# A change to a kernel

A Trainium2 kernel in raw Bass. Each change is traced through the code before it is run; then its result is given, and at the end why.

## The inputs

The reference program's inputs, by name, type and shape:

~~~text
x: float32 [32, 128, 128]
ctx_768: float32 [32, 128, 96]
L0_xattn_ln1_g: float32 [128]
L0_xattn_ln1_b: float32 [128]
L0_xattn_Wq1: float32 [128, 1024]
L0_xattn_Wk1: float32 [128, 1024]
L0_xattn_Wv1: float32 [128, 1024]
L0_xattn_Wo1: float32 [1024, 128]
L0_xattn_bo1: float32 [128]
L0_xattn_ln2_g: float32 [128]
L0_xattn_ln2_b: float32 [128]
L0_xattn_Wq2: float32 [128, 1024]
L0_xattn_Wk2: float32 [96, 1024]
L0_xattn_Wv2: float32 [96, 1024]
L0_xattn_Wo2: float32 [1024, 128]
L0_xattn_bo2: float32 [128]
L0_xattn_ln3_g: float32 [128]
L0_xattn_ln3_b: float32 [128]
L0_xattn_Wp: float32 [128, 1024]
L0_xattn_bp: float32 [1024]
L0_xattn_Wf2: float32 [512, 128]
L0_xattn_bf2: float32 [128]
L1_xattn_Wq: float32 [128, 128]
L1_xattn_bq: float32 [128]
L1_xattn_Wk: float32 [96, 128]
L1_xattn_bk: float32 [128]
L1_xattn_Wv: float32 [96, 128]
L1_xattn_bv: float32 [128]
L1_xattn_Wo: float32 [128, 128]
L1_xattn_bo: float32 [128]
L1_xattn_ln_g: float32 [128]
L1_xattn_ln_b: float32 [128]
L1_xattn_W1: float32 [128, 512]
L1_xattn_b1: float32 [512]
L1_xattn_W2: float32 [512, 128]
L1_xattn_b2: float32 [128]
L2_xattn_Wq: float32 [128, 1024]
L2_xattn_Wk: float32 [96, 1024]
L2_xattn_Wv: float32 [96, 1024]
L2_xattn_Wo: float32 [1024, 128]
L2_xattn_bo: float32 [128]
L2_xattn_gamma: float32 [128]
L2_xattn_beta: float32 [128]
L3_xattn_Wq: float32 [128, 128]
L3_xattn_Wk: float32 [128, 96]
L3_xattn_Wv: float32 [128, 96]
L3_xattn_Wo: float32 [128, 128]
L3_xattn_bo: float32 [128]
~~~

## The kernel

This version passes the check below. Parts that the changes do not touch are left out, as marked.

~~~python
from contextlib import ExitStack
import concourse.bass as bass
from concourse import mybir
FP32 = mybir.dt.float32
ALU = mybir.AluOpType
ACT = mybir.ActivationFunctionType
AX = mybir.AxisListType
BATCHES, TOKENS, DIM = 32, 128, 128
CTX = 96
HEADS = 16
WIDE = 64
NARROW = DIM // HEADS
# ... lines 13 to 16 left out
SLOT_HEADS = 8
# ... lines 18 to 20 left out
    def plus(self, k):
        return At(self.n + k, self.i)
    def times(self, per, k=0):
        if self.i is None:
            return per * self.n + k
        return self.i * per + (per * self.n + k)
# ... lines 27 to 29 left out
class Ring:
    BANKS = 4
    def __init__(self, order, steps, batches):
# ... lines 33 to 36 left out
        for _, _, engine in order:
            self.per_step[engine] += 1
        self.engine = {name: engine for name, _, engine in order}
        for step in steps:
            for name, lag, engine in order:
# ... lines 42 to 57 left out
def pipeline(engine, step, first, last, steady_first, steady_last, before_loop=lambda: None):
# ... lines 59 to 66 left out
    for t in range(steady_first + count, last + 1):
        step(At(t))
def build(nc, a, out):
    ctx = ExitStack()
    with ctx:
        def sb(name, shape):
            return ctx.enter_context(nc.sbuf_tensor(name, shape, FP32))
        def sem(name):
            return ctx.enter_context(nc.semaphore(name))
# ... lines 76 to 90 left out
        head_mask = sb("head_mask", [128, SLOT_HEADS])
# ... lines 92 to 176 left out
        with nc.sbuf_tensor("ctx_rows", [TOKENS, BATCHES, CTX], FP32) as ctx_rows:
            with nc.allow_non_contiguous_dma(reason="a few hundred bias elements, once"):
                attention(nc, "L0a", x, x, None, W["L0a", "q"], W["L0a", "k"], W["L0a", "v"], W["L0a", "o"],
                          ident, minus_half, eps, bias["L0a"], norm["ln1"], head=WIDE, kv_rows=DIM,
                          scale=WIDE ** -0.5, waits=[(loaded["x_early"], 16), (loaded["L0a_in"], 16 * 4)],
                          late_weights=(loaded["L0a"], L0A_LATE), late_x=(loaded["x"], X_LATE),
                          sync_program=later_loads)
            with ExitStack() as work:
                banks = work.enter_context(nc.psum_tensor("setup_banks", [128, 8, BANK], FP32))
                block = work.enter_context(nc.Block())
                @block.gpsimd
                def _(pool):
# ... lines 189 to 192 left out
                    for lo in (0, 64):
                        for base, sign in ((0, 1), (NARROW - 1, -1)):
                            pool.wait_ge(mask_ready, steps)
                            part = head_mask[lo:lo + 64, :]
                            nc.gpsimd.affine_select(out=part, in_=part, compare_op=ALU.is_ge, fill=0.0, base=base,
                                                    pattern=[[-NARROW * sign, SLOT_HEADS]],
# ... lines 199 to 202 left out
                def _(pe):
                    pe.wait_ge(loaded["ctx"], 16)
                    for n in range(BATCHES // 4):
                        if n >= 4:
                            pe.wait_ge(ctx_bank_copied, n - 3)
                        for k in range(4):
                            last = nc.tensor.transpose(banks[0:CTX, 4 + n % 4, 128 * k:128 * k + 128],
                                                       ctx_rows[:, 4 * n + k, :], ident[:, :])
                        last.then_inc(ctx_bank_full, 1)
# ... lines 212 to 234 left out
        attention(nc, "L0b", x, x, ctxT, W["L0b", "q"], W["L0b", "k"], W["L0b", "v"], W["L0b", "o"],
                  ident, minus_half, eps, bias["L0b"], norm["ln2"], head=WIDE, kv_rows=CTX, scale=WIDE ** -0.5,
# ... lines 237 to 239 left out
        with nc.sbuf_tensor("y", [TOKENS, BATCHES, DIM], FP32) as y:
            attention(nc, "L1", x, y, ctxT, W["L1", "q"], W["L1", "k"], W["L1", "v"], W["L1", "o"],
                      ident, minus_half, eps, bias["L1"], None, head=NARROW, kv_rows=CTX + 1, scale=NARROW ** -0.5,
                      waits=[(loaded["L1"], loads["L1"])], q_bias=bq, head_mask=head_mask)
            feed_forward(nc, "L1ff", x, y, w1, w2, b1, bias["L1ff"], norm["L1_ln"], ident, minus_half, eps, gated=False,
                         waits=[(loaded["L1"], loads["L1"])])
        attention(nc, "L2", x, x, ctxT, W["L2", "q"], W["L2", "k"], W["L2", "v"], W["L2", "o"],
                  ident, minus_half, eps, bias["L2"], norm["L2_ln"], head=WIDE, kv_rows=CTX, scale=1.0,
                  out_scale=WIDE ** -0.5, waits=[(loaded["L2"], loads["L2"])])
        attention(nc, "L3", x, x, ctxT, W["L3", "qT"], W["L3", "kT"], W["L3", "vT"], W["L3", "oT"],
                  ident, minus_half, eps, bias["L3"], None, head=NARROW, kv_rows=CTX, scale=NARROW ** -0.5,
                  waits=[(loaded["L3"], loads["L3"])], head_mask=head_mask, store=(out_dram, stored))
def attention(nc, layer, x, dst, ctxT, wq, wk, wv, wo, ident, minus_half, eps, bias_o, norm, *, head, kv_rows,
              scale, waits, q_bias=None, head_mask=None, out_scale=1.0, late_weights=None, late_x=None,
              sync_program=None, store=None):
    wide = head == WIDE
    residual = dst is x
    self_attention = ctxT is None
    if wide:
        order = [("Wo", -1, "dve"), ("T0", 0, "act"), ("T1", 0, "act"), ("q0", 2, "act"), ("k0", 2, "act"),
# ... lines 260 to 267 stand in the diff
    chunks = INNER // 128
    half_rows = 64
    last_v, last_pv = ("v1", "PV1") if wide else ("v0", "PV0")
    GROUP = 4
    QUAD = DIM // 4
    SKEW = QUAD + NARROW
    def here(at, lag):
        return 0 <= at.n + lag < BATCHES
    with ExitStack() as ctx:
        def sb(name, shape):
            return ctx.enter_context(nc.sbuf_tensor(f"{layer}_{name}", shape, FP32))
        def sem(name):
            return ctx.enter_context(nc.semaphore(f"{layer}_{name}"))
        rows_h = sb("rows_h", [TOKENS, DIM])
        hT = sb("hT", [DIM, 2, TOKENS])
        cT = None if self_attention else sb("cT", [kv_rows, 2, TOKENS])
        if wide:
            qT = sb("qT", [128, 2, chunks, TOKENS])
            kT = sb("kT", [128, 2, chunks, TOKENS])
            v = sb("v", [TOKENS, 2, INNER])
            oT = sb("oT", [128, chunks, TOKENS])
        else:
            qT = sb("qT", [128, 2, TOKENS])
            kT = sb("kT", [128, 2, TOKENS])
            k_apart = sb("k_apart", [128, 2, SLOT_HEADS, TOKENS])
            v = sb("v", [TOKENS, 2, 4, 4 * SKEW])
            oT = sb("oT", [128, 1, TOKENS])
            inv_wide = sb("inv_wide", [TOKENS, 2, HEADS, NARROW])
            invT = sb("invT", [128, TOKENS])
        probs = sb("probs", [TOKENS, 2, SLOT_HEADS, TOKENS])
        probsT = sb("probsT", [TOKENS, HEADS, TOKENS])
        x_bias = sb("x_bias", [TOKENS, 2, DIM]) if residual else None
        stats = sb("stats", [TOKENS, 2, 6])
        wait_carrier = sb("wait_carrier", [TOKENS, 1])
        moments = sb("moments", [TOKENS, 2, 2])
        var_eps = sb("var_eps", [TOKENS, 2, 1])
        rstd = sb("rstd", [TOKENS, 2, 1])
        row_max = sb("row_max", [TOKENS, 2, SLOT_HEADS])
        neg_max = sb("neg_max", [TOKENS, SLOT_HEADS])
        sums = sb("sums", [TOKENS, 2, 2, GROUP])
        inv_sum = sb("inv_sum", [TOKENS, 2, 2, GROUP])
        scores = ctx.enter_context(nc.psum_tensor(f"{layer}_scores", [TOKENS, 2, 2, GROUP, TOKENS], FP32))
        ring_banks = ctx.enter_context(nc.psum_tensor(f"{layer}_ring", [128, Ring.BANKS, BANK], FP32))
        filled = {"act": sem("ring_filled_act"), "dve": sem("ring_filled_dve")}
        emptied = {"act": sem("ring_emptied_act"), "dve": sem("ring_emptied_dve")}
        if norm is not None:
            stats_ready, moments_ready = sem("stats_ready"), sem("moments_ready")
            var_ready, rstd_ready = sem("var_ready"), sem("rstd_ready")
        rows_h_ready = sem("rows_h_ready")
        if not self_attention:
            cT_ready = sem("cT_ready")
        if residual:
            x_bias_ready = sem("x_bias_ready")
        scores_full = [sem("scores_full_0"), sem("scores_full_1")]
        max_ready = [sem("max_ready_0"), sem("max_ready_1")]
        neg_max_ready = sem("neg_max_ready")
        shifted = sem("shifted")
        exp_ready = [sem("exp_ready_0"), sem("exp_ready_1")]
        sum_ready = sem("sum_ready")
        inverted = [sem("inverted_0"), sem("inverted_1")]
        if wide:
            divided = sem("divided")
        else:
            v_cleared = sem("v_cleared")
            keys_apart = sem("keys_apart")
            inv_wide_ready = sem("inv_wide_ready")
        block = ctx.enter_context(nc.Block())
        def bank(name, at):
            return ring_banks[:, ring.bank(name, at), :]
        def await_filled(engine, name, at):
            engine.wait_ge(filled[ring.engine[name]], ring.count(name, at))
        def await_emptied(engine, name, at):
            engine.wait_ge(emptied[ring.engine[name]], ring.count(name, at))
        def steps(engine, step):
            def before_loop():
                if late_x:
                    engine.wait_ge(*late_x)
            pipeline(engine, step, first, last, steady_first, steady_last, before_loop)
        if sync_program is not None:
            block.sync(sync_program)
        @block.tensor
        def _(pe):
            for semaphore, value in waits:
                pe.wait_ge(semaphore, value)
            def start_fill(name, at):
                before = ring.before(name, at)
                if before:
                    pe.wait_ge(emptied[before[0]], before[1])
                return bank(name, at)
            def filled_by(instruction, name):
                instruction.then_inc(filled[ring.engine[name]], 1)
            def score(at, s):
                p = at.n % 2
                if wide:
                    await_emptied(pe, f"q{s}", at)
# ... lines 363 to 375 stand in the diff
                            to, q, k = scores[:, s, r, i, :], qT[part, p, c, :], kT[part, p, c, :]
                        else:
                            to, q = scores[:, s, r, :, :], qT[part, p, :]
                            k = k_apart[part, p, GROUP * s:GROUP * (s + 1), :]
                        last = nc.tensor.matmul(to, q, k, start=True, stop=True, tile_position=(half_rows * r, 0))
                last.then_inc(scores_full[s], 1)
            def transpose_probs(at, n):
                s, r = divmod(n, 2)
                if r == 0:
# ... lines 385 to 391 stand in the diff
                                               ident[:, :])
                filled_by(last, f"T{n}")
            def project_T(name, at, w, src, src_rows, n):
                to = start_fill(name, at)
                for c in range(4):
                    last = nc.tensor.matmul(to[:, TOKENS * c:TOKENS * (c + 1)],
                                            w[0:src_rows, BANK * n + 128 * c:BANK * n + 128 * (c + 1)],
                                            src, start=True, stop=True)
                filled_by(last, name)
            def await_kv_source(at):
                if not self_attention:
                    pe.wait_ge(cT_ready, at.times(1, 1))
            def kv_source(at):
                return (hT if self_attention else cT)[0:kv_rows, at.n % 2, :]
            def queries_keys(at, n):
                if n == 0:
                    await_emptied(pe, "hT", at)
                    await_kv_source(at)
                if wide:
                    project_T(f"q{n}", at, wq, hT[:, at.n % 2, :], DIM, n)
                    project_T(f"k{n}", at, wk, kv_source(at), kv_rows, n)
                else:
                    to = start_fill("qk", at)
                    nc.tensor.matmul(to[:, 0:TOKENS], wq[:, :], hT[:, at.n % 2, :], start=True, stop=True)
                    filled_by(nc.tensor.matmul(to[:, TOKENS:2 * TOKENS], wk[0:kv_rows, :], kv_source(at),
                                               start=True, stop=True), "qk")
            def values(at, n):
                if late_weights and at.n == 0 and n == 0:
                    pe.wait_ge(*late_weights)
                to = start_fill(f"v{n}", at)
                cols = BANK if wide else DIM
                filled_by(nc.tensor.matmul(to[:, 0:cols], kv_source(at), wv[0:kv_rows, cols * n:cols * (n + 1)],
                                           start=True, stop=True), f"v{n}")
            def weigh_wide(at, s):
                if s == 0:
                    await_emptied(pe, last_v, at)
                await_emptied(pe, f"T{2 * s + 1}", at)
                to = start_fill(f"PV{s}", at)
                for i in range(GROUP):
                    for r in range(2):
                        h = 2 * (GROUP * s + i) + r
                        last = nc.tensor.matmul(to[WIDE * r:WIDE * (r + 1), TOKENS * i:TOKENS * (i + 1)],
                                                v[:, at.n % 2, WIDE * h:WIDE * (h + 1)],
                                                probsT[:, SLOT_HEADS * s + GROUP * r + i, :],
                                                start=True, stop=True, tile_position=(0, WIDE * r))
                filled_by(last, f"PV{s}")
            def weigh_narrow(at):
                await_emptied(pe, last_v, at)
                await_emptied(pe, "T3", at)
                to = start_fill("PV0", at)
                for j in range(4):
                    for g in range(4):
                        r, s = divmod(g, 2)
                        last = nc.tensor.matmul(to[QUAD * g:QUAD * (g + 1), 0:TOKENS],
                                                v[:, at.n % 2, g, QUAD * j:QUAD * (j + 1)],
                                                probsT[:, SLOT_HEADS * s + GROUP * r + j, :],
                                                start=j == 0, stop=j == 3, tile_position=(0, QUAD * g))
                filled_by(last, "PV0")
            def transpose_inverses(at):
                pe.wait_ge(inv_wide_ready, at.times(1, 1))
                filled_by(nc.tensor.transpose(start_fill("iT", at)[:, 0:TOKENS],
                                              inv_wide[:, at.n % 2, :, :].rearrange("p h d -> p (h d)"),
                                              ident[:, :]), "iT")
            def transpose_h(at):
                pe.wait_ge(rows_h_ready, at.times(1, 1))
                filled_by(nc.tensor.transpose(start_fill("hT", at)[:, 0:TOKENS], rows_h[:, :], ident[:, :]), "hT")
            def project_out(at):
                await_emptied(pe, last_pv, at)
                to = start_fill("Wo", at)
                pieces = chunks if wide else 1
                for c in range(pieces):
                    w = wo[:, c, :] if wide else wo[:, :]
                    last = nc.tensor.matmul(to[:, 0:DIM], oT[:, c, :], w, start=c == 0, stop=c == pieces - 1)
                filled_by(last, "Wo")
# ... lines 466 to 477 stand in the diff
                if here(t, 1):
                    score(t.plus(1), 1)
                if here(t, 0):
                    transpose_probs(t, 2)
                    transpose_probs(t, 3)
                if wide and here(t, 2):
                    queries_keys(t.plus(2), 1)
                if here(t, 1):
                    values(t.plus(1), 0)
                    if wide:
                        values(t.plus(1), 1)
                if not wide and here(t, 0):
# ... lines 490 to 500 stand in the diff
            if not wide:
                act.wait_ge(v_cleared, 1)
            def copied(to, src):
                nc.scalar.activation(to, src, ACT.Copy).then_inc(emptied["act"], 1)
            def exponentiate_0(at, r):
                if r == 0:
                    act.wait_ge(neg_max_ready, at.times(1, 1))
                    if at.n >= 1:
                        act.wait_ge(inverted[0], at.times(1, 0))
                for i in range(GROUP):
# ... lines 511 to 518 stand in the diff
                                     scale=scale).then_inc(exp_ready[1], 1)
            def projections(at, n):
                p = at.n % 2
                if wide:
                    for name, to in ((f"q{n}", qT), (f"k{n}", kT)):
                        await_filled(act, name, at)
                        copied(to[:, p, 4 * n:4 * n + 4, :].rearrange("p c t -> p (c t)"), bank(name, at))
                else:
                    await_filled(act, "qk", at)
                    if at.n >= 2:
                        act.wait_ge(keys_apart, at.times(1, -1))
                    src = bank("qk", at)
                    if q_bias is None:
                        nc.scalar.activation(qT[:, p, :], src[:, 0:TOKENS], ACT.Copy)
                    else:
                        nc.scalar.activation(qT[:, p, :], src[:, 0:TOKENS], ACT.Identity, bias=q_bias[:, :])
                    copied(kT[:, p, :], src[:, TOKENS:2 * TOKENS])
            def values(at):
                if wide:
                    for n in range(2):
                        await_filled(act, f"v{n}", at)
                        copied(v[:, at.n % 2, BANK * n:BANK * (n + 1)], bank(f"v{n}", at))
                else:
                    await_filled(act, "v0", at)
                    copied(v[:, at.n % 2, :, :].rearrange("p g (j k) -> p g j k", k=SKEW)[:, :, :, 0:NARROW],
                           bank("v0", at)[:, 0:DIM].rearrange("p (g j d) -> p g j d", j=4, d=NARROW))
            def turned_probs(at, n):
# ... lines 546 to 565 stand in the diff
                    await_filled(act, "iT", t)
                    copied(invT[:, :], bank("iT", t)[:, 0:TOKENS])
                if here(t, 1):
                    exponentiate_1(t.plus(1))
            steps(act, step)
        @block.vector
        def _(dve):
            if not wide:
                nc.vector.memset(v[:, :, :, :], 0.0).then_inc(v_cleared, 1)
            for semaphore, value in waits:
                dve.wait_ge(semaphore, value)
            def statistics(at):
                p = at.n % 2
                nc.vector.bn_stats(stats[:, p, :], x[:, at.index, :]).then_inc(stats_ready, 1)
                dve.wait_ge(stats_ready, at.times(1, 1))
                nc.vector.memset(wait_carrier[:, :], 0.0)
                nc.vector.bn_aggr(moments[:, p, :], stats[:, p, :]).then_inc(moments_ready, 1)
            def normalise(at):
                p = at.n % 2
                dve.wait_ge(moments_ready, at.times(1, 1))
                dve.wait_ge(rstd_ready, at.times(1, 1))
                if at.n >= 1:
                    await_filled(dve, "hT", at.plus(-1))
                nc.vector.tensor_scalar(rows_h[:, :], x[:, at.index, :], moments[:, p, 0:1], rstd[:, p, :],
                                        ALU.subtract, ALU.mult).then_inc(rows_h_ready, 1)
            def slot(s):
                return scores[:, s, :, :, :].rearrange("p r i k -> p (r i) k")
            def row_maxima(at, s):
                dve.wait_ge(scores_full[s], at.times(1, 1))
                nc.vector.tensor_reduce(row_max[:, s, :], slot(s), AX.X, ALU.max).then_inc(max_ready[s], 1)
# ... lines 596 to 602 stand in the diff
                if at.n >= 1:
                    await_filled(dve, "T3", at.plus(-1))
                nc.vector.tensor_tensor(probs[:, 1, :, :], slot(1),
                                        row_max[:, 1, :].unsqueeze(2).to_broadcast([TOKENS, SLOT_HEADS, TOKENS]),
                                        ALU.subtract).then_inc(shifted, 1)
            def add_up(at):
                dve.wait_ge(exp_ready[1], at.times(1, 1))
                nc.vector.tensor_reduce(sums[:, :, 1, :], probs[:, 1, :, :].rearrange("p (r i) k -> p r i k", r=2),
# ... lines 611 to 617 stand in the diff
                    dve.wait_ge(divided, at.times(2, s - 1))
                nc.vector.reciprocal(inv_sum[:, :, s, :], sums[:, :, s, :]).then_inc(inverted[s], 1)
            def repeat_inverses(at):
                dve.wait_ge(inverted[1], at.times(1, 1))
                nc.vector.tensor_copy(inv_wide[:, at.n % 2, :, :],
                                      inv_sum[:, :, :, :].rearrange("p r s i -> p (r s i)").unsqueeze(2)
                                      .to_broadcast([TOKENS, HEADS, NARROW])).then_inc(inv_wide_ready, 1)
            def weighted_wide(at, s):
                await_filled(dve, f"PV{s}", at)
                nc.vector.tensor_copy(oT[:, GROUP * s:GROUP * (s + 1), :].rearrange("p c t -> p (c t)"),
                                      bank(f"PV{s}", at)).then_inc(emptied["dve"], 1)
            def weighted_narrow(at):
                await_emptied(dve, "iT", at)
                await_filled(dve, "PV0", at)
                nc.vector.tensor_tensor(oT[:, 0, :], bank("PV0", at)[:, 0:TOKENS], invT[:, :],
                                        ALU.mult).then_inc(emptied["dve"], 1)
            def turned_h(at):
                await_filled(dve, "hT", at)
                src = bank("hT", at)[:, 0:TOKENS]
                if norm is None:
                    nc.vector.tensor_copy(hT[:, at.n % 2, :], src).then_inc(emptied["dve"], 1)
                else:
                    nc.vector.tensor_scalar(hT[:, at.n % 2, :], src, norm[0][:, :], norm[1][:, :],
                                            ALU.mult, ALU.add).then_inc(emptied["dve"], 1)
            def finish(at):
                await_filled(dve, "Wo", at)
                if residual:
                    dve.wait_ge(x_bias_ready, at.times(1, 1))
                    plus = x_bias[:, at.n % 2, :]
                else:
                    plus = bias_o[:, :]
                src = bank("Wo", at)[:, 0:DIM]
                if out_scale == 1.0:
                    done = nc.vector.tensor_tensor(dst[:, at.index, :], src, plus, ALU.add)
                else:
                    done = nc.vector.scalar_tensor_tensor(dst[:, at.index, :], src, out_scale, plus,
                                                          ALU.mult, ALU.add)
                done.then_inc(emptied["dve"], 1)
            def step(t):
# ... lines 657 to 669 stand in the diff
                    weighted_wide(t, 0)
                if norm is not None and here(t, 3):
                    normalise(t.plus(3))
                if here(t, 1):
                    row_maxima(t.plus(1), 1)
# ... lines 675 to 685 stand in the diff
        @block.gpsimd
        def _(pool):
            for semaphore, value in waits:
                pool.wait_ge(semaphore, value)
            def inverse_deviation(at):
                p = at.n % 2
                pool.wait_ge(moments_ready, at.times(1, 1))
                if at.n >= 2:
                    pool.wait_ge(rows_h_ready, at.times(1, -1))
                nc.gpsimd.tensor_tensor(var_eps[:, p, :], moments[:, p, 1:2], eps[:, :], ALU.add).then_inc(var_ready, 1)
                pool.wait_ge(var_ready, at.times(1, 1))
                nc.gpsimd.tensor_tensor(rstd[:, p, :], var_eps[:, p, :], minus_half[:, :],
                                        ALU.pow).then_inc(rstd_ready, 1)
            def copy_rows(at):
                if at.n >= 1:
                    await_filled(pool, "hT", at.plus(-1))
                nc.gpsimd.tensor_copy(rows_h[:, :], x[:, at.index, :]).then_inc(rows_h_ready, 1)
            def add_bias(at):
                if late_weights and at.n == 0:
                    pool.wait_ge(*late_weights)
                if at.n >= 2:
                    await_emptied(pool, "Wo", at.plus(-2))
                nc.gpsimd.tensor_tensor(x_bias[:, at.n % 2, :], x[:, at.index, :], bias_o[:, :],
                                        ALU.add).then_inc(x_bias_ready, 1)
            def stage_context(at):
                if at.n >= 2:
                    await_filled(pool, last_v, at.plus(-2))
                nc.gpsimd.tensor_copy(cT[0:kv_rows, at.n % 2, :],
                                      ctxT[0:kv_rows, at.index, :]).then_inc(cT_ready, 1)
            def set_keys_apart(at):
                p = at.n % 2
                await_emptied(pool, "qk", at)
                nc.gpsimd.tensor_tensor(k_apart[:, p, :, :],
                                        kT[:, p, :].unsqueeze(1).to_broadcast([128, SLOT_HEADS, TOKENS]),
                                        head_mask[:, :].unsqueeze(2).to_broadcast([128, SLOT_HEADS, TOKENS]),
                                        ALU.mult).then_inc(keys_apart, 1)
            def divide(at, s):
                pool.wait_ge(inverted[s], at.times(1, 1))
                to = probs[:, s, :, :].rearrange("p (r i) k -> p r i k", r=2)
                nc.gpsimd.tensor_tensor(to, to, inv_sum[:, :, s, :].unsqueeze(3)
                                        .to_broadcast([TOKENS, 2, GROUP, TOKENS]), ALU.mult).then_inc(divided, 1)
            def step(t):
                if norm is not None and here(t, 4):
                    inverse_deviation(t.plus(4))
                if norm is None and here(t, 3):
                    copy_rows(t.plus(3))
                if residual and here(t, 1):
                    add_bias(t.plus(1))
                if not wide and here(t, 2):
                    set_keys_apart(t.plus(2))
                if wide and here(t, 0):
                    divide(t, 1)
                if not self_attention and here(t, 3):
                    stage_context(t.plus(3))
                if wide and here(t, 1):
                    divide(t.plus(1), 0)
            steps(pool, step)
        if store is not None:
            @block.sync
            def _(sp):
                out_dram, stored = store
                for b in range(BATCHES):
                    await_emptied(sp, "Wo", At(b))
                    sp.dma_start(out_dram[:, b, :], dst[:, b, :]).then_inc(stored, 16)
                sp.wait_ge(stored, 16 * BATCHES)
def feed_forward(nc, layer, x, src, w_in, w_out, b_in, bias_out, norm, ident, minus_half, eps, *, gated, waits):
    SIZE = 2
    GROUPS = BATCHES // SIZE
    CHUNKS = FF_HIDDEN // 128
    add_src = src is not x
    def here(at, lag):
        return 0 <= at.n + lag < GROUPS
    with ExitStack() as ctx:
        def sb(name, shape):
            return ctx.enter_context(nc.sbuf_tensor(f"{layer}_{name}", shape, FP32))
        def sem(name):
            return ctx.enter_context(nc.semaphore(f"{layer}_{name}"))
# ... lines 763 to 768 left out
        hT = sb("hT", [DIM, 2, SIZE * TOKENS])
# ... lines 770 to 773 left out
        out_banks = ctx.enter_context(nc.psum_tensor(f"{layer}_out", [128, 2, BANK], FP32))
        turn_banks = ctx.enter_context(nc.psum_tensor(f"{layer}_turn", [128, 2, BANK], FP32))
# ... lines 776 to 799 left out
        def _(pe):
            for semaphore, value in waits:
                pe.wait_ge(semaphore, value)
            def transpose_rows(at):
# ... lines 804 to 806 left out
                for k in range(SIZE):
                    last = nc.tensor.transpose(turn_banks[:, at.n % 2, 128 * k:128 * (k + 1)], rows_h[:, k, :],
                                               ident[:, :])
                last.then_inc(turned, 1)
            def expand(at):
                pe.wait_ge(hT_ready, at.times(1, 1))
                for c in range(CHUNKS):
# ... lines 814 to 820 left out
                    nc.tensor.matmul(gate_bank(c), w_in[:, gate_col:gate_col + 128], hT[:, at.n % 2, :],
                                     start=True, stop=True).then_inc(gate_full, 1)
                    if gated:
                        if at.n > 0 or c >= 2:
                            pe.wait_ge(hidden_ready, before)
                        nc.tensor.matmul(value_bank(c), w_in[:, 128 * c:128 * c + 128],
                                         hT[:, at.n % 2, :], start=True, stop=True).then_inc(value_full, 1)
            def contract(at):
# ... lines 829 to 831 left out
                for k in range(SIZE):
                    for c in range(CHUNKS):
                        last = nc.tensor.matmul(out_banks[:, at.n % 2, 128 * k:128 * (k + 1)],
                                                hidden[:, at.n % 2, c, 128 * k:128 * (k + 1)], w_out[:, c, :],
                                                start=c == 0, stop=c == CHUNKS - 1)
                last.then_inc(out_full, 1)
# ... lines 838 to 867 left out
        def _(dve):
# ... lines 869 to 888 left out
            def scale_turned(at):
                dve.wait_ge(turned, at.times(1, 1))
                nc.vector.tensor_scalar(hT[:, at.n % 2, :], turn_banks[:, at.n % 2, 0:SIZE * TOKENS], norm[0][:, :], norm[1][:, :],
# ... lines 892 to 899 left out
            def finish(at):
                dve.wait_ge(out_full, at.times(1, 1))
                dve.wait_ge(base_ready, at.times(SIZE, SIZE))
                nc.vector.tensor_tensor(x[:, bass.ds(at.times(SIZE), SIZE), :],
                                        out_banks[:, at.n % 2, 0:SIZE * DIM].rearrange("p (k d) -> p k d", k=SIZE),
                                        base[:, at.n % 2, :, :], ALU.add).then_inc(out_added, 1)
            def step(t):
# ... lines 907 to 914 left out
                if here(t, 0):
                    finish(t)
# ... lines 917 to 949 left out
def kernel(**inputs):
# ... lines 951 to 963 left out
    done = _run(nc, [arrays], core_ids=[0])
    return done.results[0]["out_x"]
~~~

## The check

Each version is built for the chip and then run in the instruction-level simulator with its race detector on. The run must end, and the outputs must be finite and agree with the reference within bounds. A version can fail by a data race, a semaphore race, a deadlock, NaN or inf, wrong values, a read of memory that it has not written, or a refusal by the build. The simulator fills memory that was never written with NaN and refuses most reads of bytes that still belong to an earlier tile.

## Change 1, to the kernel above

~~~diff
--- before.py
+++ after.py
@@ -260,8 +260,8 @@
                  ("PV0", 0, "dve"), ("T2", 0, "act"), ("T3", 0, "act"), ("q1", 2, "act"), ("k1", 2, "act"),
                  ("v0", 1, "act"), ("v1", 1, "act"), ("hT", 3, "dve"), ("PV1", 0, "dve")]
     else:
-        order = [("Wo", -1, "dve"), ("T0", 0, "act"), ("T1", 0, "act"), ("qk", 2, "act"), ("T2", 0, "act"),
-                 ("T3", 0, "act"), ("v0", 1, "act"), ("iT", 0, "act"), ("hT", 3, "dve"), ("PV0", 0, "dve")]
+        order = [("PV0", -1, "dve"), ("qk", 2, "act"), ("T0", 0, "act"), ("T1", 0, "act"), ("Wo", -1, "dve"),
+                 ("T2", 0, "act"), ("T3", 0, "act"), ("v0", 1, "act"), ("iT", 0, "act"), ("hT", 3, "dve")]
     first, last = -4, BATCHES
     steady_first, steady_last = 3, BATCHES - 5
     ring = Ring(order, range(first, last + 1), BATCHES)
@@ -363,13 +363,12 @@
                     await_emptied(pe, f"k{s}", at)
                 else:
                     pe.wait_ge(keys_apart, at.times(1, 1))
-                if at.n >= 1:
-                    if s == 0:
-                        pe.wait_ge(exp_ready[0], at.times(1, 0))
-                    else:
-                        pe.wait_ge(shifted, at.times(1, 0))
+                if at.n >= 1 and s == 1:
+                    pe.wait_ge(shifted, at.times(1, 0))
                 for i in range(GROUP if wide else 1):
                     for r in range(2):
+                        if at.n >= 1 and s == 0 and i == 0:
+                            pe.wait_ge(exp_ready[0], at.times(2, r - 1))
                         part = slice(half_rows * r, half_rows * (r + 1))
                         if wide:
                             c = GROUP * s + i
@@ -385,7 +384,7 @@
                     if wide:
                         pe.wait_ge(divided, at.times(2, s + 1))
                     else:
-                        pe.wait_ge(exp_ready[s], at.times(1, 1))
+                        pe.wait_ge(exp_ready[s], at.times(2, 2) if s == 0 else at.times(1, 1))
                 to = start_fill(f"T{n}", at)
                 for i in range(GROUP):
                     last = nc.tensor.transpose(to[:, TOKENS * i:TOKENS * (i + 1)], probs[:, s, GROUP * r + i, :],
@@ -466,12 +465,18 @@
             def step(t):
                 if here(t, 1):
                     score(t.plus(1), 0)
-                if here(t, -1):
+                if wide and here(t, -1):
                     project_out(t.plus(-1))
+                if not wide and here(t, -1):
+                    weigh_narrow(t.plus(-1))
+                if not wide and here(t, 2):
+                    queries_keys(t.plus(2), 0)
                 if here(t, 0):
                     transpose_probs(t, 0)
                     transpose_probs(t, 1)
-                if here(t, 2):
+                if not wide and here(t, -1):
+                    project_out(t.plus(-1))
+                if wide and here(t, 2):
                     queries_keys(t.plus(2), 0)
                 if wide and here(t, 0):
                     weigh_wide(t, 0)
@@ -490,11 +495,8 @@
                     transpose_inverses(t)
                 if here(t, 3):
                     transpose_h(t.plus(3))
-                if here(t, 0):
-                    if wide:
-                        weigh_wide(t, 1)
-                    else:
-                        weigh_narrow(t)
+                if wide and here(t, 0):
+                    weigh_wide(t, 1)
             steps(pe, step)
         @block.scalar
         def _(act):
@@ -511,8 +513,7 @@
                     n = GROUP * r + i
                     done = nc.scalar.activation(probs[:, 0, n, :], scores[:, 0, r, i, :], ACT.Exp, scale=scale,
                                                 bias=neg_max[:, n:n + 1], accum_out=sums[:, r, 0, i:i + 1])
-                if r == 1:
-                    done.then_inc(exp_ready[0], 1)
+                done.then_inc(exp_ready[0], 1)
             def exponentiate_1(at):
                 act.wait_ge(shifted, at.times(1, 1))
                 nc.scalar.activation(probs[:, 1, :, :], probs[:, 1, :, :], ACT.Exp,
@@ -546,20 +547,34 @@
                 await_filled(act, f"T{n}", at)
                 copied(probsT[:, GROUP * n:GROUP * (n + 1), :].rearrange("p h t -> p (h t)"), bank(f"T{n}", at))
             def step(t):
-                if here(t, 0):
-                    turned_probs(t, 0)
-                    turned_probs(t, 1)
-                if here(t, 2):
-                    projections(t.plus(2), 0)
-                if here(t, 1):
-                    exponentiate_0(t.plus(1), 0)
-                if here(t, 0):
-                    turned_probs(t, 2)
-                    turned_probs(t, 3)
-                if here(t, 1):
-                    exponentiate_0(t.plus(1), 1)
-                if wide and here(t, 2):
-                    projections(t.plus(2), 1)
+                if wide:
+                    if here(t, 0):
+                        turned_probs(t, 0)
+                        turned_probs(t, 1)
+                    if here(t, 2):
+                        projections(t.plus(2), 0)
+                    if here(t, 1):
+                        exponentiate_0(t.plus(1), 0)
+                    if here(t, 0):
+                        turned_probs(t, 2)
+                        turned_probs(t, 3)
+                    if here(t, 1):
+                        exponentiate_0(t.plus(1), 1)
+                    if here(t, 2):
+                        projections(t.plus(2), 1)
+                else:
+                    if here(t, 2):
+                        projections(t.plus(2), 0)
+                    if here(t, 1):
+                        exponentiate_0(t.plus(1), 0)
+                    if here(t, 0):
+                        turned_probs(t, 0)
+                        turned_probs(t, 1)
+                    if here(t, 1):
+                        exponentiate_0(t.plus(1), 1)
+                    if here(t, 0):
+                        turned_probs(t, 2)
+                        turned_probs(t, 3)
                 if here(t, 1):
                     values(t.plus(1))
                 if not wide and here(t, 0):
@@ -596,7 +611,7 @@
                 dve.wait_ge(max_ready[s], at.times(1, 1))
             def negate_maxima(at):
                 if at.n >= 1:
-                    dve.wait_ge(exp_ready[0], at.times(1, 0))
+                    dve.wait_ge(exp_ready[0], at.times(2, 0))
                 nc.vector.tensor_scalar(neg_max[:, :], row_max[:, 0, :], -scale, None,
                                         ALU.mult).then_inc(neg_max_ready, 1)
             def subtract_maxima(at):
@@ -611,7 +626,7 @@
                                         AX.X, ALU.add).then_inc(sum_ready, 1)
             def invert(at, s):
                 if s == 0:
-                    dve.wait_ge(exp_ready[0], at.times(1, 1))
+                    dve.wait_ge(exp_ready[0], at.times(2, 2))
                 else:
                     dve.wait_ge(sum_ready, at.times(1, 1))
                 if wide and at.n >= 1:
@@ -657,13 +672,17 @@
                 if here(t, 1):
                     row_maxima(t.plus(1), 0)
                     negate_maxima(t.plus(1))
-                if here(t, -1):
+                if not wide and here(t, -1):
+                    weighted_narrow(t.plus(-1))
+                if wide and here(t, -1):
                     finish(t.plus(-1))
                 if here(t, 0):
                     add_up(t)
                     invert(t, 1)
                     if not wide:
                         repeat_inverses(t)
+                if not wide and here(t, -1):
+                    finish(t.plus(-1))
                 if norm is not None and here(t, 4):
                     statistics(t.plus(4))
                 if wide and here(t, 0):
@@ -675,11 +694,8 @@
                     subtract_maxima(t.plus(1))
                 if here(t, 3):
                     turned_h(t.plus(3))
-                if here(t, 0):
-                    if wide:
-                        weighted_wide(t, 1)
-                    else:
-                        weighted_narrow(t)
+                if wide and here(t, 0):
+                    weighted_wide(t, 1)
                 if here(t, 1):
                     invert(t.plus(1), 0)
             steps(dve, step)
~~~

### Trace

1. Hunks in order.
 - Narrow ring order: PV0 moves to lag -1 and first, qk goes second, and Wo goes between T1 and T2. Ring banks and the filled/emptied counts are touched.
 - `score`: the wait on `exp_ready[0]` moves inside the r loop at 2n + r - 1. PSUM `scores`.
 - `transpose_probs`: for s = 0, narrow waits for 2n + 2.
 - PE `step`: narrow `weigh_narrow(t-1)`, `queries_keys(t+2)` and `project_out(t-1)` are moved. `probsT`, `v`, `oT`.
 - `exponentiate_0`: an increment after each r.
 - ACT `step`: the narrow branch runs projections, exp r = 0, T0, T1, exp r = 1, T2, T3. `probs`, `probsT`.
 - DVE: counts 2n and 2n + 2 on `exp_ready[0]`; `weighted_narrow(t-1)` and `finish(t-1)` are moved. `oT`, `invT`.

2. Ring order. Narrow has 10 fills a step. The list is PV0, qk, T0, T1, Wo, T2, T3, v0, iT, hT.
 - PE issues weigh(t-1), qk(t+2), T0, T1, Wo(t-1), T2, T3, v0(t+1), iT(t), hT(t+3): the same order.
 - ACT empties qk, T0, T1, T2, T3, v0, iT: the same relative order.
 - DVE empties PV0(t-1), Wo(t-1), hT(t+3): the same.
 - At t = 32, PV0(31) and Wo(31) still run, and `last = BATCHES` covers them. The bank formula is left out, but the fill count per step is unchanged and no mismatch shows.

3. Counts of `exp_ready[0]`. Batch n adds two, so after batch n-1 with r = 0 the value is 2n - 1, and after r = 1 it is 2n.
 - `at.times(2, r - 1)` for n = 1 gives 1 then 2; for n = 10, 19 then 20; for n = 31, 61 then 62.
 - Each (s, r) of `scores` is 4*128*4 = 2048 bytes, one bank. PE may write r = 0 while ACT reads r = 1 in another bank.
 - The wide loop runs i = 0 for both r first, so both waits precede i >= 1. `negate_maxima` at 2n and `invert` at 2n + 2 match. One engine increments, in queue order, so the counting closes.

4. Does `weigh_narrow(t-1)` still find its data? It reads `probsT` and `v[(t-1)%2]` in step t.
 - ACT overwrites `probsT` with T0(t) only after `await_filled(act, "T0")`, and PE issues that transpose after PV0(t-1). The Trainium skill (PSUM page) states that matmuls complete in program order.
 - v(t+1) goes into the same slot, behind filled v0(t+1), also later than PV0(t-1). Both close.

5. Is single-buffered `invT` overwritten too early? ACT writes invT(t) after filled iT(t).
 - Before iT(t), PE passed `project_out(t-1)`, whose `await_emptied(pe, last_pv, at)` needs `weighted_narrow(t-1)` complete. That operation is the reader of invT(t-1). Closed by a semaphore.
 - `oT` is written by `weighted_narrow(t)` after filled PV0(t), behind Wo(t-1) on PE. Closed.

6. qk comes earlier.
 - For t = 5, ACT writes qT and kT slot 1 for batch 7 after filled qk(7). The reader score(5, 1) was issued in step 4. kT also waits for `keys_apart` >= 6, the end of set_keys_apart(5).
 - hT(7) was emptied in step 4. These close, and none of them waits for a later step.

7. The narrow ACT branch: `exponentiate_0(t.plus(1), 0)` now precedes `turned_probs(t, 0)`.
 - The write is `nc.scalar.activation(probs[:, 0, n, :], ...)` with `n = GROUP * r + i`. For r = 0 that is heads 0 to 3 of slot 0.
 - `probs` is `[TOKENS, 2, SLOT_HEADS, TOKENS]`. Index 2 is s, not batch parity, so batch t+1 reuses the bytes of batch t.
 - The reader is T0(t): `nc.tensor.transpose(..., probs[:, s, GROUP * r + i, :], ...)` with `divmod(0, 2)` = (0, 0), the same heads 0 to 3.
 - Question: does anything make the write wait for that read?

8. The waits in front of the write, one by one, for t = 0 and batch 1.
 - `neg_max_ready` >= 2: DVE `negate_maxima(1)`, which follows row_maxima(1, 0), which waits for `scores_full[0]` >= 2 from score(1, 0). PE issues score(1, 0) first in step 0, before T0(0).
 - `inverted[0]` >= 1: `invert(0, 0)`, after `exp_ready[0]` >= 2. It shows that the exps of batch 0 finished, not that they were transposed.
 - `projections(2, 0)` earlier on ACT awaits filled qk(2). PE issues qk(2) before T0(0), so it proves nothing about T0(0).
 - `negate_maxima`'s own `exp_ready[0]` wait concerns ACT's progress only.
 - The old order had `turned_probs(t, 0)` and `turned_probs(t, 1)` in front of exp r = 0, whose `await_filled` on T0 and T1 gave this edge. The narrow branch puts them after.

9. Does the opposite direction order it? T0(0) waits for `exp_ready[0]` >= 2, already true after batch 0, and for its ring bank, last held by an older fill. Neither bounds it against the exp of batch 1. The value could already be 3 when PE tests it, and >= 2 still passes. A middle trip, t = 10, has the same shape: the writer waits for neg_max_ready >= 12 and inverted[0] >= 11, while T0(10) has no edge to it.

10. Neighbours. Exp r = 1 writes heads 4 to 7 after `turned_probs(t, 1)`, so T1 is protected. Slot 1 is protected by `await_filled(dve, "T3", at.plus(-1))` in `subtract_maxima`. The wide branch keeps the T0 and T1 waits before exp r = 0. Only heads 0 to 3 of slot 0 in narrow layers are bare.

11. Weighing. L0a and L0b are wide and should go through. L1 is the first narrow layer, and in its step 0 an ACT write and a PE read of the same SBUF bytes have no ordering edge. This holds on every schedule as a missing edge, whereas wrong values would need PE to lag, and after qk it has T0 next. No cycle of waits and no ambiguous semaphore count appeared. The race detector is expected to report it first.

Verdict before the run: it fails with a data race (chance of passing: 4 in 100).

### Result

The version failed with a data race.

~~~text
RaceCondition: Single-core race (core 0)
WRITE(L1_probs) without proper synchronization with prior op READ(L1_probs) which is PE instruction #5141, but this WRITE is only synchronized with PE instructions through #5140.
Prior Instruction I-5451 :  PE Matmult wait:S[L1_ring_emptied_act]>=2 out=[dt.float32@L1_ring_set+1536:[[2048, 128], [1, 128]]] in=[dt.float32@ident_set:[[128, 128], [1, 128]], dt.float32@L1_probs_set:[[2048, 128], [1, 128]]] start_tensor_calc=True stop_tensor_calc=True is_transpose=True tile_size=(128, 128) tile_position=(0, 0) 
Current Instruction I-6172 : ACT Activation wait:S[L1_inverted_0]>=1 out=[dt.float32@L1_probs_set:[[2048, 128], [1, 128]], dt.float32@L1_sums_set:[[16, 128], [1, 1]]] in=[dt.float32@L1_scores_set:[[2048, 128], [1, 128]], dt.float32@L1_neg_max_set:[[8, 128], [1, 1]], 0.3535533905932738, 0] func=ActivationFunctionType.Exp 
~~~

## Trying a fix

Steps 7 and 8 found this fault: PE #5141, a transpose, reads `L1_probs`; the ACT Exp, waiting on `L1_inverted_0` >= 1, overwrites it, synchronized only through #5140. The narrow write needs the previous batch's T0 fill, as a wait in `exponentiate_0`, leaving the new order.

~~~diff
--- before.py
+++ after.py
@@ -510,4 +510,6 @@
                     if at.n >= 1:
                         act.wait_ge(inverted[0], at.times(1, 0))
+                        if not wide:
+                            await_filled(act, "T0", at.plus(-1))
                 for i in range(GROUP):
                     n = GROUP * r + i
~~~

The fill of T0(t) is counted when its four transposes are done, so heads 0 to 3 are free before the exp of batch t+1. PE reaches T0(t) after qk(t+2); T0 needs exps of batch t and the bank of iT(t-1), both finished in ACT's previous step, so no cycle appears. `ring.count` serves this lag already. The left-out `Ring` lines, and a later fault that the race hid, remain the risks; both look small. Chance of passing: 90 in 100.

The patched version passed the check.

The pass confirms that the edge was missing and that, with the edge in place, nothing else in change 1 fails the check; the patched version was not run on a chip. The patch cures the fault: the new emptying order stays, and only the overlap of the r = 0 exps of slot 0 with T0(t) is given up. The wait could also stand in the narrow branch of ACT's `step`. The forecast's "the bank of iT(t-1)", a likely reading of left-out `Ring` lines, misses t = 0, where the bank is that of qk(1), and t = 30 and 31, where the same reading gives T3(t-1), since the hT and qk fills have run out. ACT empties these too in its previous step, so the argument against a cycle stands.

## Why change 1 failed

The rule, from the code and the message, is that an overwrite of bytes that another engine reads must be ordered after that read, by a wait or a chain of waits. Before the change, the `await_filled` in `turned_probs(t, 0)` and `turned_probs(t, 1)` stood ahead of the write on ACT. The Trainium skill (architecture page) calls unsynchronised access by independent engines a real hazard, so a chip could transpose the wrong probabilities if PE lags; not run.

The trace in hindsight. The trace's forecast was right, and steps 7 and 8 decided it. The race came in L1 at t = 0, as step 11 placed it. Recounting the fills from hT(0) as 0 gives T0(0) index 7, likely bank 3, after qk(1); this fits the printed wait of 2 and offset 1536. Step 2 rested on the left-out bank formula and said so. The first run stopped before the closings in steps 3 to 6 could all be tested; the patched version ran through with them unchanged, and the check found no fault there.

To carry over. When a consumer's await moves behind a producer's next write on the same queue, check whether that write reuses bytes that another engine still reads, and whether any remaining wait of the writer, directly or through a chain, reaches the old read.
